# A change to a kernel

A Trainium2 kernel in raw Bass. Each change is traced through the code before it is run; then its result is given, and at the end why.

## The inputs

The reference program's inputs, by name, type and shape:

~~~text
x: float32 [8, 256, 256]
ctx_1024: float32 [8, 256, 256]
mask_BxS2_bf1: bool [8, 256]
L0_attn_w_cq: float32 [256, 96]
L0_attn_g_qnorm: float32 [96]
L0_attn_w_dq_nope: float32 [96, 512]
L0_attn_w_dq_rope: float32 [96, 1024]
L0_attn_w_ckv: float32 [256, 32]
L0_attn_g_kvnorm: float32 [32]
L0_attn_w_dk_nope: float32 [32, 512]
L0_attn_w_dv: float32 [32, 512]
L0_attn_w_krope: float32 [256, 64]
L0_attn_w_imp: float32 [256, 1]
L0_attn_w_selk: float32 [256, 1536]
L0_attn_w_selv: float32 [256, 512]
L0_attn_w_wink: float32 [256, 1536]
L0_attn_w_winv: float32 [256, 512]
L0_attn_w_gate: float32 [256, 3]
L0_attn_w_proj: float32 [512, 256]
L0_xattn_Wq: float32 [256, 256]
L0_xattn_bq: float32 [256]
L0_xattn_Wk: float32 [256, 256]
L0_xattn_bk: float32 [256]
L0_xattn_Wv: float32 [256, 256]
L0_xattn_bv: float32 [256]
L0_xattn_Wo: float32 [256, 256]
L0_xattn_bo: float32 [256]
L0_ffn_W1: float32 [8, 256, 1024]
L0_ffn_b1: float32 [8, 1024]
L0_ffn_W2: float32 [8, 1024, 256]
L0_ffn_b2: float32 [8, 256]
L0_ffn_Wr: float32 [256, 8]
L0_ffn_br: float32 [8]
~~~

## The kernel

This version passes the check below. Parts that the changes do not touch are left out, as marked.

~~~python
from contextlib import ExitStack
import numpy as np
import concourse.bass as bass
from concourse import mybir
F32 = mybir.dt.float32
F32R = mybir.dt.float32r
BF16 = mybir.dt.bfloat16
U8 = mybir.dt.uint8
ALU = mybir.AluOpType
ACT = mybir.ActivationFunctionType
AX = mybir.AxisListType.X
P = 128
NB, T, C = 8, 256, 256
NT = T // P
NC = C // P
NH = 16
HD = 32
QK = 3 * HD
HW = NH * HD
QL, KL = 96, 32
KEEP = 64
# ... lines 22 to 25 left out
NE, HID = 8, 1024
NTOK = NB * T
TILES = NTOK // P
# ... lines 29 to 33 left out
NCH = NTOK // CH
LOW = -3.0e38
MASK_FILL = -1.0e8
BREATHERS = (5, 9, 13)
HEAD_START = 2
VECTOR_TURNS = (0, 4, 8, 12)
ATT_SCALE = 1.0 / float(np.sqrt(np.float32(QK)))
X_SCALE = 1.0 / float(np.sqrt(np.float32(XD)))
LN_EPS, RMS_EPS = 1e-5, 1e-6
SEG = [(0, 0, 128, 128, 0, 0), (0, 128, 64, 0, 1, 1), (0, 192, 256, 0, 1, 2),
       (1, 0, 64, 0, 0, 1), (1, 64, 128, 128, 0, 2), (1, 192, 256, 0, 1, 0)]
# ... lines 45 to 51 stand in the diff
        eng.sem_inc(s, PRIMED)
class Signal:
    def __init__(self, sem, per, base=0):
        self.sem, self.per, self.base = sem, per, base
    def at(self, i, k):
        return i * self.per + (k + self.base)
# ... lines 58 to 61 left out
    def add(self, name, bank, ahead=False):
        assert ahead or not self.ahead.get(bank), (name, bank)
        self.place[name] = (bank, self.count.get(bank, 0), ahead)
        self.count[bank] = self.count.get(bank, 0) + 1
        self.ahead[bank] = self.ahead.get(bank, 0) + ahead
    def bank(self, name):
        return self.place[name][0]
    def full_sem(self, name):
        return self.full[self.bank(name)]
    def free_sem(self, name):
        return self.free[self.bank(name)]
# ... lines 73 to 76 left out
    def after(self, name, i):
        return self.before(name, i) + 1
    def turns(self, bank, i):
        return i * self.count[bank] + (self.ahead[bank] + PRIMED)
class Chain:
    def __init__(self, sem, per=0, i=0):
        self.sem, self.per, self.i, self.n = sem, per, i, 0
    def step(self):
        self.n += 1
        return self.sem
    def value(self):
# ... lines 88 to 93 stand in the diff
            next(side, None)
    for _ in side:
        pass
def block_plan(full, free):
    plan = BankPlan(full, free)
    for h in range(NH):
        for half in range(2):
            if h >= HEAD_START:
                plan.add(("s", h, half), f"S{2 * (h % 2) + half}")
        for half in range(2):
# ... lines 104 to 110 left out
    plan.add("x1T", "T0")
    plan.add("qx", "S0")
    n = 0
    for name in ("kxT", "qxT"):
        for t in range(NT):
            for g in range(2):
                plan.add((name, t, g), ("T0", "S1", "S0")[n % 3])
                n += 1
    for h in range(NH):
        plan.add(("sx", h), f"S{h % 2}")
# ... lines 121 to 127 stand in the diff
            ("q", 0, "a"), ("q", 0, "b"), ("q", 0, "n"), ("q", 0, "c"),
            ("q", 1, "a"), ("q", 1, "b"), ("q", 1, "n"), ("q", 1, "c"),
            ("v1", 0), "pos", ("v1", 1), "xsel", ("ks", "a"), ("ks", "b"), ("ks", "n"), "vs")):
        plan.add(name, f"S{2 + n % 2}", ahead=True)
    for n, name in enumerate((
# ... lines 133 to 136 left out
    for h in range(HEAD_START):
        for half in range(2):
            plan.add(("s", h, half), f"S{2 * (h % 2) + half}", ahead=True)
    return plan
def attention_block(nc, x2_rows, w):
    ctx = ExitStack()
    with ctx:
        def sb(name, shape, dt=F32):
            return ctx.enter_context(nc.sbuf_tensor(name, shape, dt))
        def sem(name):
            return ctx.enter_context(nc.semaphore(name))
        BANKS = ("S0", "S1", "S2", "S3", "T0", "T1", "O", "X")
        pst = {b: ctx.enter_context(nc.psum_tensor(f"ps_{b}", [P, 512], F32)) for b in BANKS}
        plan = block_plan({b: sem(f"full_{b}") for b in BANKS}, {b: sem(f"free_{b}") for b in BANKS})
        def ps(name):
# ... lines 152 to 163 stand in the diff
        wx_v = sb("wx_v", [P, NC, C])
        wx_o = sb("wx_o", [P, 4, C])
        rows = sb("rows", [P, 4, C])
        g_q = sb("g_q", [P, QL])
        g_kv = sb("g_kv", [P, KL])
        cs = sb("cs", [P, 2, NT, HD])
# ... lines 170 to 176 left out
        halves = sb("halves", [P, 4])
# ... lines 178 to 206 left out
        v1 = sb("v1_sb", [P, NT, HW])
# ... lines 208 to 227 stand in the diff
        rden = sb("rden", [P, 2, 6])
        oT = sb("oT", [P, 4, T])
        x1 = sb("x1", [P, NT, C])
        st = sb("st", [P, NT, 8])
        mv = sb("mv", [P, NT, 2])
        ve = sb("ve", [P, NT])
        rstd = sb("rstd", [P, NT])
# ... lines 235 to 244 left out
        x_in = Signal(sem("x_in"), 16)
        c_in = Signal(sem("ctx_in"), 48)
        first_sb = Signal(sem("first_sb"), 1)
        sumsq = Signal(sem("sumsq"), 1)
        rms_sb = Signal(sem("rms_sb"), 1)
        lat_sb = Signal(sem("lat_sb"), 1)
        gate_max = Signal(sem("gate_max"), 1)
        gate_exp = Signal(sem("gate_exp"), 1)
        gate_done = Signal(sem("gate_done"), 1)
        sel_sb = Signal(sem("sel_sb"), 1)
        pick_sb = Signal(sem("pick_sb"), 1)
        rope_in = Signal(sem("rope_in"), 5)
        rope_out = Signal(sem("rope_out"), 10, PRIMED)
        nope_sb = Signal(sem("nope_sb"), 7)
        ctx_turned = Signal(sem("ctx_turned"), 1)
        score_sb = Signal(sem("score_sb"), 2 * NH)
        exp_done = Signal(sem("exp_done"), 2 * NH)
        rden_sb = Signal(sem("rden_sb"), 2 * NH)
        prob_sb = Signal(sem("prob_sb"), 2 * NH)
        pv_done = Signal(sem("pv_done"), 2 * NH)
        xres_sb = Signal(sem("xres_sb"), 1)
        x2_sb = Signal(sem("x2_sb"), 1)
        x2_out = Signal(sem("x2_out"), 16, PRIMED)
        m_used = Signal(sem("mask_used"), 1)
        var_sb = Signal(sem("var_sb"), 2)
        rstd_sb = Signal(sem("rstd_sb"), 2)
        x1_sb = Signal(sem("x1_sb"), 1)
        x1b_sb = Signal(sem("x1b_sb"), 1)
        kx_part = Signal(sem("kx_part"), 1)
        qx_part = Signal(sem("qx_part"), 3)
        kx_sb = Signal(sem("kx_split"), 1)
        qx_sb = Signal(sem("qx_split"), 3)
# ... lines 277 to 292 left out
        def _(sp):
            n = 0
            def load(dst, src):
# ... lines 296 to 298 left out
                sp.dma_start(dst, src, allow_slow_non_contiguous=True).then_inc(signal, 16)
# ... lines 300 to 339 left out
            def turn(i, load_x):
# ... lines 341 to 345 left out
                if load_x:
# ... lines 347 to 350 left out
                    sp.dma_start(xin[:, :, :], x_rows[2:NB][i]).then_inc(x_in.sem, 16)
                sp.wait_ge(x2_sb.sem, x2_sb.at(i, 1))
                sp.sem_inc(s_pass, 1)
                sp.dma_start(x2_rows[i], x1[:, :, :]).then_inc(x2_out.sem, 16)
# ... lines 355 to 361 left out
            sp.wait_ge(x2_sb.sem, x2_sb.at(NB - 1, 1))
            sp.dma_start(x2_rows[NB - 1], x1[:, :, :]).then_inc(x2_out.sem, 16)
            sp.wait_ge(x2_out.sem, x2_out.at(NB, 0))
        @block.gpsimd
        def _(pool):
            prime(pool, [rope_out.sem])
            ch = Chain(s_const)
            pool.memset(wx_o[:, :, :], 0.0).then_inc(ch.step(), 1)
            pool.memset(ones[:, :], 1.0).then_inc(ch.step(), 1)
            pool.memset(vx[:, :, :], 0.0).then_inc(ch.step(), 1)
            pool.memset(halves[:, :], -0.5).then_inc(ch.step(), 1)
            pool.wait_ge(ch.sem, ch.value())
            pool.affine_select(out=ident[:, :], in_=ones[:, :], compare_op=ALU.is_equal, fill=0.0,
                               base=0, pattern=[[-1, P]], channel_multiplier=1).then_inc(ch.step(), 1)
            pool.affine_select(out=upper[:, :], in_=ones[:, :], compare_op=ALU.is_ge, fill=0.0,
                               base=0, pattern=[[1, P]], channel_multiplier=-1).then_inc(ch.step(), 1)
# ... lines 378 to 384 left out
            pool.affine_select(out=cmask[:, P:2 * P], in_=cmask[:, P:2 * P], compare_op=ALU.is_ge,
                               fill=LOW, base=0, pattern=[[-1, P]], channel_multiplier=1).then_inc(ch.step(), 1)
            for t in range(NT):
                pool.affine_select(out=tie[:, t, :], in_=tie[:, t, :], compare_op=ALU.is_gt,
                                   fill=0.0, base=P * t, pattern=[[-1, T]], channel_multiplier=1).then_inc(ch.step(), 1)
            assert ch.n == CONSTS
            pool.wait_ge(w_first_in, 16 * N_FIRST)
            def front(i):
                for _ in range(4):
                    yield
                pool.wait_ge(sumsq.sem, sumsq.at(i, 1))
                pool.tensor_tensor(rs[:, :], ss[:, :], halves[:, :], ALU.pow).then_inc(rms_sb.sem, 1)
                def rope_sums(u):
# ... lines 398 to 409 stand in the diff
                    if stage in (5, 7, 11, 13, 19):
                        rope_sums((5, 7, 11, 13, 19).index(stage))
                    yield
# ... lines 413 to 428 stand in the diff
                pool.tensor_tensor(rstd[:, :], ve[:, :], halves[:, 0:NT], ALU.pow).then_inc(rstd_sb.sem, 1)
                yield
                yield
                pool.wait_ge(plan.full_sem("x1T"), plan.after("x1T", i))
                pool.tensor_tensor(x1[:, :, :], x1[:, :, :],
                                   rows[:, 3:4, :].to_broadcast([P, NT, C]), ALU.add
                                   ).then_inc(x1b_sb.sem, 1)
                yield
# ... lines 437 to 443 stand in the diff
                for _ in range(3, 7):
                    yield
# ... lines 446 to 462 stand in the diff
                pass
        @block.scalar
        def _(act):
            act.wait_ge(s_absorb, 1)
            act.copy(w_q[:, 3, :], pst["S0"][0:QL, :]).then_inc(s_absorbed, 1)
            act.wait_ge(w_first_in, 16 * N_FIRST)
            act.wait_ge(s_const, CONSTS)
            def evacuate(i, name, dst, src, scale=None):
                act.wait_ge(plan.full_sem(name), plan.after(name, i))
                if scale is None:
                    ins = act.copy(dst, src)
                else:
                    ins = act.activation(dst, src, ACT.Copy, scale=scale)
                ins.then_inc(plan.free_sem(name), 1)
                return ins
            def front(i):
                def nope(u):
                    rows_, n = unit_rows(u)
# ... lines 481 to 509 left out
                act.activation(gl[:, 3:6], gl[:, 0:3], ACT.Exp, bias=gl[:, 6:7], scale=1.0 / T,
                               accum_out=gl[:, 7:8]).then_inc(gate_exp.sem, 1)
# ... lines 512 to 547 left out
                evacuate(i, "vs", vs[:, :], ps("vs")[0:KEEP, :], gate[0:KEEP, 1:2])
                yield
                yield
                evacuate(i, ("ksT", 0), kT[:, 0:8, 0:KEEP],
                         ps(("ksT", 0))[0:QK, :].rearrange("p (h t) -> p h t", h=8))
# ... lines 553 to 584 stand in the diff
                yield
                yield
                evacuate(i, "x1T", x1T[:, :, :], ps("x1T")[:, :].rearrange("p (c t) -> p c t", c=NC))
# ... lines 588 to 592 left out
                def split_turn(name, dst, t, g):
# ... lines 594 to 599 left out
                for part, (a, b) in enumerate(((1, 3), (4, 6), (7, 8))):
                    act.wait_ge(qx_part.sem, qx_part.at(i, part + 1))
                    act.copy(split[:, :, a:b, :],
                             split[:, :, a - 1:a, :].to_broadcast([P, NT * NH, b - a, XD])
# ... lines 604 to 606 left out
                split_turn("qxT", qxT, 1, 1)
# ... lines 608 to 617 stand in the diff
                def turn_probs_x(h):
                    if h in VECTOR_TURNS:
                        return
                    if h >= PT_SLOTS:
                        act.wait_ge(pv_done.sem, pv_done.at(i, NH + h - PT_SLOTS + 1))
                    evacuate(i, ("pxT", h), pTx[:, h % PT_SLOTS, :], ps(("pxT", h))[:, :])
                for h in range(NH + 4):
                    if 3 <= h < NH + 3:
# ... lines 626 to 642 stand in the diff
            dve.memset(pst["T1"][:, :], 0.0).then_inc(s_wide, 1)
            dve.wait_ge(w_first_in, 16 * N_FIRST)
            dve.wait_ge(s_const, CONSTS)
            def front(i):
                c = Chain(s_front, FRONT_STEPS, i)
                def rope_products(u, k):
                    rows_, n = unit_rows(u)
# ... lines 650 to 659 stand in the diff
                        if k == 1 and m == 0:
# ... lines 661 to 679 left out
                for t in range(NT):
                    dve.tensor_tensor_reduce(out=sq[:, 0:QL], in0=pa[:, t, 0:QL], in1=pa[:, t, 0:QL],
                                             scale=1.0, scalar=0.0, op0=ALU.mult, op1=ALU.add,
                                             accum_out=ss[:, t:t + 1]).then_inc(c.step(), 1)
                    dve.wait_ge(c.sem, c.value())
                    dve.tensor_tensor_reduce(out=sq[:, 0:KL], in0=pa[:, t, QL:QL + KL],
                                             in1=pa[:, t, QL:QL + KL],
                                             scale=1.0, scalar=0.0, op0=ALU.mult, op1=ALU.add,
                                             accum_out=ss[:, 2 + t:3 + t]).then_inc(c.step(), 1)
                    dve.wait_ge(c.sem, c.value())
                dve.tensor_scalar(ss[:, 0:2], ss[:, 0:2], 1.0 / QL, RMS_EPS, ALU.mult, ALU.add).then_inc(c.step(), 1)
# ... lines 691 to 707 left out
                dve.tensor_tensor(k1r[:, :, HD:2 * HD], ktmp[:, 0], ktmp[:, 2], ALU.subtract).then_inc(c.step(), 1)
# ... lines 709 to 744 left out
                dve.tensor_reduce(scol[:, :], cmp1[:, :, 0:P], AX, ALU.add).then_inc(c.step(), 1)
# ... lines 746 to 752 left out
                dve.tensor_tensor(cmp1[:, :, :], cmp1[:, :, :], cmp2[:, :, :], ALU.add).then_inc(c.step(), 1)
                dve.wait_ge(c.sem, c.value())
                dve.tensor_reduce(rank[:, :], cmp1[:, :, :], AX, ALU.add).then_inc(c.step(), 1)
# ... lines 756 to 790 left out
                                    ).then_inc(plan.free_sem(("ksT", 1)), 1)
# ... lines 792 to 802 stand in the diff
                    if n in (0, 3):
                        dve.wait_ge(plan.full_sem(f), plan.after(f, i))
                        dve.sem_inc(s_pass, 1)
                    a = SEG_AT[n]
                    ins = dve.tensor_tensor_reduce(
                        out=sm[:, h % 2, a:a + width], in0=ps(f)[:, off:off + width],
                        in1=cmask[:, m:m + width], scale=1.0, scalar=LOW, op0=ALU.add, op1=ALU.max,
                        accum_out=mx[:, h % 2, n:n + 1])
                    if n in (2, 5):
                        ins.then_inc(plan.free_sem(f), 1)
                dve.wait_ge(plan.free_sem(("s", h, 0)), plan.after(("s", h, 0), i))
# ... lines 814 to 834 stand in the diff
                dve.wait_ge(plan.full_sem(f), plan.after(f, i))
                dve.tensor_tensor(x1[:, :, :], ps(f)[:, :].rearrange("p (t c) -> p t c", t=NT),
                                  base[:, :, :], ALU.add).then_inc(plan.free_sem(f), 1)
                dve.wait_ge(plan.free_sem(f), plan.after(f, i))
                for t in range(NT):
                    dve.bn_stats(st[:, t, 0:6], x1[:, t, :]).then_inc(c.step(), 1)
                dve.wait_ge(c.sem, c.value())
                dve.sem_inc(s_pass, 1)
                for t in range(NT):
                    dve.bn_aggr(mv[:, t, :], st[:, t, 0:6]).then_inc(c.step(), 1)
                dve.wait_ge(c.sem, c.value())
                dve.tensor_scalar(ve[:, :], mv[:, :, 1:2].rearrange("p t o -> p (t o)"), LN_EPS, None,
                                  ALU.add).then_inc(var_sb.sem, 1)
            def normalise(i, k, done):
                dve.wait_ge(rstd_sb.sem, rstd_sb.at(i, k))
                for t in range(NT):
                    last = dve.tensor_scalar(x1[:, t, :], x1[:, t, :], mv[:, t, 0:1], rstd[:, t:t + 1],
                                             ALU.subtract, ALU.mult)
                last.then_inc(done.sem, 1)
            def cross(i, following):
# ... lines 855 to 861 left out
                dve.tensor_scalar(fill, mrow[:, :], 1.0, -MASK_FILL / X_SCALE,
                                  ALU.subtract, ALU.mult).then_inc(c.step(), 1)
# ... lines 864 to 879 left out
                dve.tensor_copy(split[:, :, 0, :], grouped(lin32)).then_inc(c.step(), 1)
                dve.wait_ge(c.sem, c.value())
                dve.tensor_tensor(grouped(rem), grouped(lin32), split[:, :, 0, :], ALU.subtract).then_inc(c.step(), 1)
# ... lines 883 to 885 left out
                dve.tensor_tensor(grouped(rem), grouped(rem), split[:, :, 1, :], ALU.subtract).then_inc(c.step(), 1)
# ... lines 887 to 911 left out
                dve.tensor_copy(split[:, :, 0, :], grouped(lin32)).then_inc(qx_part.sem, 1)
                dve.wait_ge(qx_part.sem, qx_part.at(i, 1))
                dve.tensor_tensor(grouped(rem), grouped(lin32), split[:, :, 0, :], ALU.subtract).then_inc(c.step(), 1)
# ... lines 915 to 917 left out
                dve.tensor_tensor(grouped(rem), grouped(rem), split[:, :, 3, :], ALU.subtract).then_inc(c.step(), 1)
# ... lines 919 to 924 left out
                def scores_x(h):
                    dve.wait_ge(exp_done.sem, exp_done.at(i, NH + h - 1))
# ... lines 927 to 929 left out
                    for q in range(NT):
                        ins = dve.tensor_tensor_reduce(
                            out=smx[:, h % 2, T * q:T * q + T], in0=ps(f)[:, T * q:T * q + T],
                            in1=fill, scale=1.0, scalar=LOW, op0=ALU.add, op1=ALU.max,
                            accum_out=mx[:, h % 2, q:q + 1])
                    ins.then_inc(plan.free_sem(f), 1)
                    dve.wait_ge(plan.free_sem(f), plan.after(f, i))
                    dve.tensor_scalar(nmx[:, h % 2, 0:NT], mx[:, h % 2, 0:NT], -X_SCALE, None, ALU.mult
                                      ).then_inc(score_sb.sem, 1)
                def turn_probs_x(h):
                    if h not in VECTOR_TURNS:
                        return
                    f = ("pxT", h)
                    dve.wait_ge(plan.full_sem(f), plan.after(f, i))
                    if h >= PT_SLOTS:
                        dve.wait_ge(pv_done.sem, pv_done.at(i, NH + h - PT_SLOTS + 1))
                    dve.tensor_copy(pTx[:, h % PT_SLOTS, :], ps(f)[:, :]).then_inc(plan.free_sem(f), 1)
                for h in range(NH + 4):
                    if h < NH:
                        scores_x(h)
                    if 1 <= h < NH + 1:
# ... lines 951 to 974 stand in the diff
                pass
        @block.tensor
        def _(pe):
            prime(pe, [*plan.full.values(), *plan.free.values()])
# ... lines 979 to 981 left out
            stage = pr[0:HD, :, :].rearrange("p a b -> p (a b)")
            for h in range(NH):
                last = mm(pst["S0"][0:QL, HD * h:HD * h + HD], stage[:, QL * h:QL * h + QL],
# ... lines 985 to 1004 left out
            def front(i):
                def turn_rows(u, groups):
                    kind, t = UNITS[u]
                    rows_, n = unit_rows(u)
# ... lines 1009 to 1012 left out
                    width = P if kind == "q" else QK
# ... lines 1014 to 1126 left out
            def scores(i, h):
                q0, q1 = (qT[:, h, P * q:P * q + P] for q in range(NT))
                A, B = ps(("s", h, 0)), ps(("s", h, 1))
                pe.wait_ge(plan.free_sem(("s", h, 0)), plan.before(("s", h, 0), i))
                mm(A[:, 0:P], q0, latT[:, 1, 0:P])
                mm(A[:, P:P + KEEP + T], q1[0:QK], kT[:, h, :]).then_inc(plan.full_sem(("s", h, 0)), 1)
# ... lines 1133 to 1148 stand in the diff
                            ((512, 0), (192, P), (448, 2 * P), (128, 3 * P)))):
                        f = ("pT", h, half)
                        pe.wait_ge(plan.free_sem(f), plan.before(f, i))
                        for n, (a, dst) in enumerate(blocks):
                            width = KEEP if half == 1 and n >= 2 else P
                            last = pe.transpose(ps(f)[0:width, dst:dst + P], p[:, a:a + width], ident[:, :])
                        last.then_inc(plan.full_sem(f), 1)
                def values(h0):
                    heads_ = range(h0, h0 + PAIR)
                    g = h0 // 4
                    if h0 % 4 == 0:
                        pe.wait_ge(plan.free_sem(("o", g)), plan.before(("o", g), i))
                    pe.wait_ge(plan.free_sem(("pT", h0 + PAIR - 1, 0)), plan.after(("pT", h0 + PAIR - 1, 0), i))
                    pe.wait_ge(plan.free_sem(("pT", h0 + PAIR - 1, 1)), plan.after(("pT", h0 + PAIR - 1, 1), i))
                    if h0 % 4 + PAIR == 4 and plan.bank(("o", g)) == "X":
                        pe.sem_inc(plan.full_sem(("o", g)), 1)
                    for piece in range(5):
                        for h in heads_:
                            j = h % 4
                            o = ps(("o", g))[HD * j:HD * j + HD, 0:T]
                            col = slice(HD * h, HD * h + HD)
                            q = pT[:, h % PT_SLOTS, :]
                            if piece == 0:
                                mm(o, v1[:, 0, col], q[:, 0:T], True, False)
                            elif piece == 1:
                                mm(o[:, P:T], v1[:, 1, col], q[:, T:T + P], False, False)
                            elif piece == 2:
                                mm(o[:, P:T], vw[:, 1, col], q[:, T + P:2 * T], False, False)
                            elif piece == 3:
# ... lines 1178 to 1191 stand in the diff
                last_heads = ("o" if name == "proj" else "ox", 3)
                pe.wait_ge(plan.free_sem(last_heads), plan.after(last_heads, i))
                for t in range(NT):
                    for g in range(4):
                        last = mm(ps(name)[:, T * t:T * t + C], oT[:, g, P * t:P * t + P], wo[:, g, :],
                                  g == 0, g == 3)
                last.then_inc(plan.full_sem(name), 1)
            def cross(i, following):
                project(i, "proj", w_proj)
                pe.wait_ge(c_in.sem, c_in.at(i, 48))
                last = transpose4(i, "ctxT", [(ps("ctxT")[:, T * c + P * t:T * c + P * t + P],
                                               cin[:, t, P * c:P * c + P])
# ... lines 1204 to 1206 left out
                def linear(name, src, wt):
# ... lines 1208 to 1246 left out
                    last.then_inc(plan.full_sem(f), 1)
# ... lines 1248 to 1254 stand in the diff
                    g = h0 // 4
                    if h0 % 4 == 0:
                        pe.wait_ge(plan.free_sem(("ox", g)), plan.before(("ox", g), i))
                    pe.wait_ge(plan.free_sem(("pxT", h0 + PAIR - 1)), plan.after(("pxT", h0 + PAIR - 1), i))
                    for k in range(NT):
                        for h in heads_:
                            j = h % 4
                            last = mm(ps(("ox", g))[HD * j:HD * j + HD, 0:T], vx[:, k, XD * h:XD * h + HD],
                                      pTx[:, h % PT_SLOTS, T * k:T * k + T], k == 0, k == NT - 1)
                            if k == NT - 1:
                                last.then_inc(pv_done.sem, 1)
                for h in range(NH + 4):
                    if h < NH:
                        scores_x(h)
                    if 3 <= h < NH + 3:
# ... lines 1270 to 1286 stand in the diff
                pass
def expert_block(nc, x2_rows, w, out):
    ctx = ExitStack()
    with ctx:
        def sb(name, shape, dt=F32):
            return ctx.enter_context(nc.sbuf_tensor(name, shape, dt))
        def sem(name):
            return ctx.enter_context(nc.semaphore(name))
# ... lines 1295 to 1309 left out
        plan = BankPlan({b: sem(f"exp_full_{b}") for b in BANKS}, {b: sem(f"exp_free_{b}") for b in BANKS})
# ... lines 1311 to 1333 left out
        rt = sb("route_t", [P, NE, TILES])
        rc = sb("route_now", [P, 2, TILES])
        half = sb("half2", [P, TILES])
# ... lines 1337 to 1341 left out
        ve = sb("ve2", [P, TILES])
        rstd = sb("rstd2", [P, TILES])
# ... lines 1344 to 1369 left out
        def _(sp):
# ... lines 1371 to 1398 left out
        def _(pool):
# ... lines 1400 to 1405 left out
            pool.affine_select(out=ident[:, :], in_=ident[:, :], compare_op=ALU.is_equal, fill=0.0,
                               base=0, pattern=[[-1, P]], channel_multiplier=1).then_inc(c.step(), 1)
            pool.affine_select(out=lower8[:, :, :], in_=lower8[:, :, :], compare_op=ALU.is_gt, fill=0.0,
                               base=0, pattern=[[1, NE], [-1, NE]], channel_multiplier=0).then_inc(c.step(), 1)
# ... lines 1410 to 1436 left out
        def _(act):
# ... lines 1438 to 1452 left out
            def turn(i, last):
                act.wait_ge(now_sb.sem, now_sb.at(i, 1))
                for s in range(STEPS):
                    for ht in range(NHT):
# ... lines 1457 to 1463 left out
                        ins = act.activation(h_sb[:, ht % 4, :], pst[plan.bank(f)][:, :], ACT.Relu,
                                             bias=b1c[:, s // NCH, ht:ht + 1])
# ... lines 1466 to 1468 left out
        def _(dve):
# ... lines 1470 to 1485 left out
            def sm(k):
# ... lines 1487 to 1597 left out
        def _(pe):
# ... lines 1599 to 1627 left out
                pe.wait_ge(pre.free_sem(("scores", j)), pre.after(("scores", j), 0))
# ... lines 1629 to 1652 left out
            def turn(i, last_turn):
# ... lines 1654 to 1669 left out
                def outputs(s):
                    e = s // NCH
                    pe.wait_ge(lo_sb.sem, lo_sb.at(i, NHT * s + NHT))
                    for tt in range(TT):
# ... lines 1674 to 1677 left out
                        for ht in range(NHT):
                            row = slice(C * (ht % 4), C * (ht % 4) + C)
# ... lines 1680 to 1695 left out
def _layouts(a):
    def heads(x, parts):
        return x.reshape(x.shape[0], NH, parts, HD).transpose(0, 2, 1, 3).reshape(x.shape[0], parts, HW)
# ... lines 1699 to 1701 left out
    at, xa, ff = "L0_attn_w_", "L0_xattn_", "L0_ffn_"
# ... lines 1703 to 1730 left out
~~~

## The check

Each version is built for the chip and then run in the instruction-level simulator with its race detector on. The run must end, and the outputs must be finite and agree with the reference within bounds. A version can fail by a data race, a semaphore race, a deadlock, NaN or inf, wrong values, a read of memory that it has not written, or a refusal by the build. The simulator fills memory that was never written with NaN and refuses most reads of bytes that still belong to an earlier tile. The race detector takes semaphore waits and drains, with what follows from them, as order. Queue order serves between TensorE's matmuls and transposes, except in the row-tile case below; on another engine it does not order a compute instruction's write after an earlier compute instruction's read, whatever the distance. It also counts as data races, when nothing orders them, two engines on one PSUM bank and 32-partition quadrant, reads included; two matmuls from different row tiles of one tiling mode into one bank and quadrant; and two Pool instructions in which different Q7 cores both read or both write the same 16 partitions, the cores being counted from each operand's start partition. A wait on an engine's compute instruction covers its earlier compute instructions. Most reads of SBUF or PSUM bytes last written under another tensor's name are refused, padding included.

## Change 1, to the kernel above

~~~diff
--- before.py
+++ after.py
@@ -45,7 +45,9 @@
 SEG_AT = [0, 128, 192, 448, 512, 640]
 SW = 896
 PT_SLOTS = 4
+PR_SLOTS = 4
 PAIR = 2
+CUT = 9
 PRIMED = 1
 def prime(eng, sems):
     for s in sems:
@@ -88,6 +90,8 @@
         return self.i * self.per + self.n
     def close(self):
         assert self.n == self.per, (self.n, self.per)
+def first_row(i):
+    return isinstance(i, int) and i == 0
 def interleave(main, side):
     for n, _ in enumerate(main):
         if n not in BREATHERS:
@@ -121,7 +125,7 @@
         plan.add(("pxT", h), "T0")
     for g in range(4):
         plan.add(("ox", g), "O")
-    plan.add("projx", "T0")
+    plan.add("projx", "O")
     for n, name in enumerate((
             "first", "imp", ("kw", 0, "a"), ("kw", 0, "b"), ("kw", 0, "n"), "gate",
             ("kw", 1, "a"), ("kw", 1, "b"), ("kw", 1, "n"), ("vw", 0), ("vw", 1),
@@ -152,12 +156,13 @@
             return pst[plan.bank(name)]
         w_first = sb("w_first", [P, NC, PA])
         w_imp = sb("w_imp", [P, NC, 1])
-        w_q = sb("w_q", [QL, 4, HW])
+        w_qd = sb("w_qd", [P, 4, HW])
+        w_q = w_qd[0:QL, :, :]
+        w_dv = w_qd[:, 0, :]
         w_kw = sb("w_kw", [P, NC, 3, HW])
         w_vw = sb("w_vw", [P, NC, HW])
         w_ks = sb("w_ks", [P, NC, 3, HW])
         w_vs = sb("w_vs", [P, NC, HW])
-        w_dv = sb("w_dv", [P, HW])
         w_proj = sb("w_proj", [P, 4, C])
         wx_q = sb("wx_q", [P, NC, C])
         wx_k = sb("wx_k", [P, NC, C])
@@ -208,20 +213,21 @@
         vw = sb("vw_sb", [P, NT, HW])
         vs = sb("vs_sb", [KEEP, HW])
         sm = sb("sm", [P, 2, SW])
-        pr = sb("pr", [P, 3, SW])
+        pr = sb("pr", [P, PR_SLOTS, SW])
         pT = sb("pT_sb", [P, PT_SLOTS, 1024])
-        sm_flat, pr_flat, pT_flat = (b.rearrange("p a b -> p (a b)") for b in (sm[:, :, :], pr[:, :, :], pT[:, :, :]))
-        smx = sm_flat[:, 0:2 * NT * T].rearrange("p (k n) -> p k n", k=2)
-        prx = pr_flat[:, 0:3 * NT * T].rearrange("p (k n) -> p k n", k=3)
+        smx, prx = sm[:, :, 0:NT * T], pr[:, :, 0:NT * T]
+        fill = sm[:, 1, NT * T:NT * T + T]
+        pT_flat = pT[:, :, :].rearrange("p a b -> p (a b)")
         pTx = pT_flat[:, 0:PT_SLOTS * NT * T].rearrange("p (k n) -> p k n", k=PT_SLOTS)
-        cmp1 = sm_flat[:, 2 * NT * T:3 * NT * T].rearrange("p (t n) -> p t n", t=NT)
-        lin32 = cmp1
+        lin32 = sb("lin32", [P, NT, C])
+        cmp1 = lin32
         rem = sb("rem", [P, NT, C])
         cmp2 = rem
-        fill = sm_flat[:, 3 * NT * T:3 * NT * T + T]
-        rt = [pr_flat[:, 3 * NT * T:3 * NT * T + HW], pr_flat[:, 3 * NT * T + HW:3 * NT * T + 2 * HW],
-              pT_flat[:, PT_SLOTS * NT * T:PT_SLOTS * NT * T + HW],
-              pT_flat[:, PT_SLOTS * NT * T + HW:PT_SLOTS * NT * T + 2 * HW]]
+        def rot_part(k, n):
+            if k < 2:
+                return pr[0:n, 2 * k:2 * k + 2, NT * T:NT * T + HW // 2].rearrange("p a (h d) -> p a h d", d=HD)
+            at = PT_SLOTS * NT * T + (k - 2) * HW
+            return pT_flat[0:n, at:at + HW].rearrange("p (a h d) -> p a h d", a=2, d=HD)
         mx = sb("mx", [P, 2, 6])
         nmx = sb("nmx", [P, 2, 6])
         den = sb("den", [P, 2, 6])
@@ -398,12 +404,13 @@
                     rows_, n = unit_rows(u)
                     if u >= 2:
                         pool.wait_ge(plan.full_sem(last_turn(u - 2)), plan.after(last_turn(u - 2), i))
-                    r = [b[0:n].rearrange("p (h d) -> p h d", h=NH) for b in rt]
+                    r = [rot_part(k, n) for k in range(4)]
+                    halves_ = rows_.rearrange("p (a h) d -> p a h d", a=2)
                     pool.wait_ge(rope_in.sem, rope_in.at(i, u + 1))
-                    pool.tensor_tensor(rows_[:, :, HD:2 * HD], r[0], r[2], ALU.subtract
+                    pool.tensor_tensor(halves_[:, :, :, HD:2 * HD], r[0], r[2], ALU.subtract
                                        ).then_inc(rope_out.sem, 1)
                     pool.wait_ge(plan.free_sem(unit_fill(u, "b")), plan.after(unit_fill(u, "b"), i))
-                    pool.tensor_tensor(rows_[:, :, 2 * HD:3 * HD], r[1], r[3], ALU.add
+                    pool.tensor_tensor(halves_[:, :, :, 2 * HD:3 * HD], r[1], r[3], ALU.add
                                        ).then_inc(rope_out.sem, 1)
                 yield
                 for stage in range(5, 20):
@@ -413,16 +420,20 @@
             def normalise(i, h):
                 pool.wait_ge(rden_sb.sem, rden_sb.at(i, h + 1))
                 for n, (half, off, width, m, q, br) in enumerate(SEG):
-                    p_ = pr[:, h % 3, SEG_AT[n]:SEG_AT[n] + width]
+                    p_ = pr[:, h % PR_SLOTS, SEG_AT[n]:SEG_AT[n] + width]
                     last = pool.tensor_tensor(p_, p_, rden[:, h % 2, n:n + 1].to_broadcast([P, width]),
                                               ALU.mult)
                 last.then_inc(prob_sb.sem, 1)
+            def head_step(i, k):
+                if 1 <= k < NH + 1:
+                    normalise(i, k - 1)
             def heads(i):
-                for h in range(1, NH):
-                    normalise(i, h)
-                    if h >= NH - 2:
+                for k in range(CUT, NH):
+                    head_step(i, k)
+                    if k >= NH - 1:
                         yield
-                for _ in range(3):
+                head_step(i, NH)
+                for _ in range(4):
                     yield
             def cross(i, following):
                 pool.wait_ge(var_sb.sem, var_sb.at(i, 1))
@@ -437,7 +448,7 @@
                 def normalise_x(h):
                     pool.wait_ge(rden_sb.sem, rden_sb.at(i, NH + h + 1))
                     for q in range(NT):
-                        p_ = prx[:, h % 3, T * q:T * q + T]
+                        p_ = prx[:, h % PR_SLOTS, T * q:T * q + T]
                         last = pool.tensor_tensor(p_, p_, rden[:, h % 2, q:q + 1].to_broadcast([P, T]),
                                                   ALU.mult)
                     last.then_inc(prob_sb.sem, 1)
@@ -446,17 +457,23 @@
                 for h in range(NH + 3):
                     if 1 <= h < NH + 1:
                         normalise_x(h - 1)
+                    if following is not None and h >= NH:
+                        head_step(following, h - NH)
                     yield
-                if following is not None:
-                    normalise(following, 0)
-                pool.wait_ge(var_sb.sem, var_sb.at(i, 2))
-                pool.tensor_tensor(rstd[:, :], ve[:, :], halves[:, 0:NT], ALU.pow).then_inc(rstd_sb.sem, 1)
+                for k in range(3, CUT):
+                    if following is not None:
+                        head_step(following, k)
+                    if k == 6:
+                        pool.wait_ge(var_sb.sem, var_sb.at(i, 2))
+                        pool.tensor_tensor(rstd[:, :], ve[:, :], halves[:, 0:NT], ALU.pow
+                                           ).then_inc(rstd_sb.sem, 1)
             def row(i, following):
                 yield from heads(i)
                 yield from cross(i, following)
             for _ in front(0):
                 pass
-            normalise(0, 0)
+            for k in range(CUT):
+                head_step(0, k)
             with pool.Fori(0, NB - 1) as i:
                 interleave(row(i, i + 1), front(i + 1))
             for _ in row(NB - 1, None):
@@ -553,32 +570,39 @@
             def heads_out(i, name, g):
                 act.wait_ge(pv_done.sem, pv_done.at(i, 4 * g + 4 + (NH if name == "ox" else 0)))
                 act.copy(oT[:, g, :], ps((name, g))[:, 0:T]).then_inc(plan.free_sem((name, g)), 1)
+            def exps(i, h):
+                act.wait_ge(score_sb.sem, score_sb.at(i, h + 1))
+                if h >= PR_SLOTS:
+                    act.wait_ge(plan.full_sem(("pT", h - PR_SLOTS, 1)), plan.after(("pT", h - PR_SLOTS, 1), i))
+                elif not first_row(i):
+                    f = ("pxT", NH + h - PR_SLOTS)
+                    act.wait_ge(plan.full_sem(f), plan.after(f, i - 1))
+                for n, (half, off, width, m, q, br) in enumerate(SEG):
+                    a = SEG_AT[n]
+                    last = act.activation(pr[:, h % PR_SLOTS, a:a + width], sm[:, h % 2, a:a + width], ACT.Exp,
+                                          bias=nmx[:, h % 2, n:n + 1], scale=ATT_SCALE,
+                                          accum_out=den[:, h % 2, n:n + 1])
+                last.then_inc(exp_done.sem, 1)
+            def turn_probs(i, h):
+                f = ("pT", h, 1)
+                if h >= PT_SLOTS:
+                    act.wait_ge(pv_done.sem, pv_done.at(i, h - PT_SLOTS + 1))
+                elif h < 2 and not first_row(i):
+                    act.wait_ge(pv_done.sem, pv_done.at(i, 2 * h - 2))
+                evacuate(i, f, pT[:, h % PT_SLOTS, 512:1024], ps(f)[:, :])
+            def head_step(i, k):
+                if 3 <= k < NH + 3:
+                    turn_probs(i, k - 3)
+                if k < NH:
+                    exps(i, k)
+                if k >= 4 and (k - 4) % 4 == 3:
+                    heads_out(i, "o", (k - 4) // 4)
             def heads(i):
-                def exps(h):
-                    act.wait_ge(score_sb.sem, score_sb.at(i, h + 1))
-                    if h >= 3:
-                        act.wait_ge(plan.full_sem(("pT", h - 3, 1)), plan.after(("pT", h - 3, 1), i))
-                    for n, (half, off, width, m, q, br) in enumerate(SEG):
-                        a = SEG_AT[n]
-                        last = act.activation(pr[:, h % 3, a:a + width], sm[:, h % 2, a:a + width], ACT.Exp,
-                                              bias=nmx[:, h % 2, n:n + 1], scale=ATT_SCALE,
-                                              accum_out=den[:, h % 2, n:n + 1])
-                    last.then_inc(exp_done.sem, 1)
-                def turn_probs(h):
-                    f = ("pT", h, 1)
-                    if h >= PT_SLOTS:
-                        act.wait_ge(pv_done.sem, pv_done.at(i, h - PT_SLOTS + 1))
-                    evacuate(i, f, pT[:, h % PT_SLOTS, 512:1024], ps(f)[:, :])
-                for h in range(NH + 4):
-                    if 3 <= h < NH + 3:
-                        turn_probs(h - 3)
-                    if h < NH:
-                        exps(h)
-                    if h >= 4 and (h - 4) % 4 == 3:
-                        heads_out(i, "o", (h - 4) // 4)
-                    if h >= NH - 1:
+                for k in range(CUT, NH + 4):
+                    head_step(i, k)
+                    if k >= NH - 1:
                         yield
-            def cross(i):
+            def cross(i, following):
                 act.wait_ge(ctx_turned.sem, ctx_turned.at(i, 1))
                 act.copy(cT[:, :, :], ps("ctxT")[:, :].rearrange("p (c t) -> p c t", c=NC)
                          ).then_inc(plan.free_sem("ctxT"), 1)
@@ -608,10 +632,11 @@
                 yield
                 def exps_x(h):
                     act.wait_ge(score_sb.sem, score_sb.at(i, NH + h + 1))
-                    if h >= 3:
-                        act.wait_ge(plan.full_sem(("pxT", h - 3)), plan.after(("pxT", h - 3), i))
+                    if h >= PR_SLOTS:
+                        f = ("pxT", h - PR_SLOTS)
+                        act.wait_ge(plan.full_sem(f), plan.after(f, i))
                     for q in range(NT):
-                        last = act.activation(prx[:, h % 3, T * q:T * q + T], smx[:, h % 2, T * q:T * q + T],
+                        last = act.activation(prx[:, h % PR_SLOTS, T * q:T * q + T], smx[:, h % 2, T * q:T * q + T],
                                               ACT.Exp, bias=nmx[:, h % 2, q:q + 1], scale=X_SCALE,
                                               accum_out=den[:, h % 2, q:q + 1])
                     last.then_inc(exp_done.sem, 1)
@@ -626,17 +651,25 @@
                         turn_probs_x(h - 3)
                     if h < NH:
                         exps_x(h)
-                    if h >= 4 and (h - 4) % 4 == 3:
+                    if following is not None and h >= NH:
+                        head_step(following, h - NH)
+                    if h in (7, 11, 15):
                         heads_out(i, "ox", (h - 4) // 4)
                     yield
-            def row(i):
+                heads_out(i, "ox", 3)
+                if following is not None:
+                    for k in range(4, CUT):
+                        head_step(following, k)
+            def row(i, following):
                 yield from heads(i)
-                yield from cross(i)
+                yield from cross(i, following)
             for _ in front(0):
                 pass
+            for k in range(CUT):
+                head_step(0, k)
             with act.Fori(0, NB - 1) as i:
-                interleave(row(i), front(i + 1))
-            for _ in row(NB - 1):
+                interleave(row(i, i + 1), front(i + 1))
+            for _ in row(NB - 1, None):
                 pass
         @block.vector
         def _(dve):
@@ -650,10 +683,11 @@
                     t = UNITS[u][1]
                     f = unit_fill(u, "ab"[k])
                     dve.wait_ge(plan.full_sem(f), plan.after(f, i))
-                    src = ps(f)[0:n, :].rearrange("p (h d) -> p h d", h=NH)
+                    src = ps(f)[0:n, :].rearrange("p (a h d) -> p a h d", a=2, d=HD)
                     for m in range(2):
-                        table = cs[0:n, m if k == 0 else 1 - m, t:t + 1, :].to_broadcast([n, NH, HD])
-                        dst = rt[2 * k + m][0:n].rearrange("p (h d) -> p h d", h=NH)
+                        table = cs[0:n, m if k == 0 else 1 - m, t:t + 1, :].unsqueeze(1).to_broadcast(
+                            [n, 2, NH // 2, HD])
+                        dst = rot_part(2 * k + m, n)
                         if k == 0:
                             dve.wait_ge(rope_out.sem, rope_out.at(i, 2 * u - 1 + m if u else 0))
                         ins = dve.tensor_tensor(dst, src, table, ALU.mult)
@@ -792,11 +826,11 @@
                 c.close()
             def denominators(i, h, k, n):
                 dve.wait_ge(exp_done.sem, exp_done.at(i, k + 1))
-                if k >= 2:
+                if k >= 2 or not first_row(i):
                     dve.wait_ge(prob_sb.sem, prob_sb.at(i, k - 1))
                 dve.reciprocal(rden[:, h % 2, 0:n], den[:, h % 2, 0:n]).then_inc(rden_sb.sem, 1)
             def scores(i, h):
-                if h >= 2:
+                if h >= 2 or not first_row(i):
                     dve.wait_ge(exp_done.sem, exp_done.at(i, h - 1))
                 for n, (half, off, width, m, q, br) in enumerate(SEG):
                     f = ("s", h, half)
@@ -814,21 +848,25 @@
                 dve.wait_ge(plan.free_sem(("s", h, 1)), plan.after(("s", h, 1), i))
                 dve.tensor_scalar(nmx[:, h % 2, :], mx[:, h % 2, :], -ATT_SCALE, None, ALU.mult
                                   ).then_inc(score_sb.sem, 1)
+            def turn_probs(i, h):
+                f = ("pT", h, 0)
+                dve.wait_ge(plan.full_sem(f), plan.after(f, i))
+                if h >= PT_SLOTS:
+                    dve.wait_ge(pv_done.sem, pv_done.at(i, h - PT_SLOTS + 1))
+                elif h < 2 and not first_row(i):
+                    dve.wait_ge(pv_done.sem, pv_done.at(i, 2 * h - 2))
+                dve.tensor_copy(pT[:, h % PT_SLOTS, 0:512], ps(f)[:, :]).then_inc(plan.free_sem(f), 1)
+            def head_step(i, k):
+                if k < NH:
+                    scores(i, k)
+                if 1 <= k < NH + 1:
+                    denominators(i, k - 1, k - 1, 6)
+                if 3 <= k < NH + 3:
+                    turn_probs(i, k - 3)
             def heads(i):
-                def turn_probs(h):
-                    f = ("pT", h, 0)
-                    dve.wait_ge(plan.full_sem(f), plan.after(f, i))
-                    if h >= PT_SLOTS:
-                        dve.wait_ge(pv_done.sem, pv_done.at(i, h - PT_SLOTS + 1))
-                    dve.tensor_copy(pT[:, h % PT_SLOTS, 0:512], ps(f)[:, :]).then_inc(plan.free_sem(f), 1)
-                for h in range(NH + 3):
-                    if HEAD_START <= h < NH:
-                        scores(i, h)
-                    if 2 <= h < NH + 1:
-                        denominators(i, h - 1, h - 1, 6)
-                    if h >= 3:
-                        turn_probs(h - 3)
-                    if h >= NH - 1:
+                for k in range(CUT, NH + 3):
+                    head_step(i, k)
+                    if k >= NH - 1:
                         yield
                 yield
             def residual_stats(i, c, f, base):
@@ -951,24 +989,25 @@
                         denominators(i, h - 1, NH + h - 1, NT)
                     if 3 <= h < NH + 3:
                         turn_probs_x(h - 3)
-                    if following is not None and NH < h <= NH + HEAD_START:
-                        dve.wait_ge(exp_done.sem, exp_done.at(i, 2 * NH))
-                        scores(following, h - NH - 1)
+                    if following is not None and h >= NH:
+                        head_step(following, h - NH)
                     yield
-                if following is not None:
-                    denominators(following, 0, 0, 6)
-                dve.wait_ge(x1b_sb.sem, x1b_sb.at(i, 1))
-                residual_stats(i, c, "projx", x1)
-                normalise(i, 2, x2_sb)
+                for k in range(4, CUT):
+                    if following is not None:
+                        head_step(following, k)
+                    if k == 6:
+                        dve.wait_ge(x1b_sb.sem, x1b_sb.at(i, 1))
+                        residual_stats(i, c, "projx", x1)
+                    if k == 8:
+                        normalise(i, 2, x2_sb)
                 c.close()
             def row(i, following):
                 yield from heads(i)
                 yield from cross(i, following)
             for _ in front(0):
                 pass
-            for h in range(HEAD_START):
-                scores(0, h)
-            denominators(0, 0, 0, 6)
+            for k in range(CUT):
+                head_step(0, k)
             with dve.Fori(0, NB - 1) as i:
                 interleave(row(i, i + 1), front(i + 1))
             for _ in row(NB - 1, None):
@@ -1133,16 +1172,16 @@
                 pe.wait_ge(plan.free_sem(("s", h, 1)), plan.before(("s", h, 1), i))
                 mm(B[:, 0:KEEP + P], q0[0:QK], kT[:, h, 0:KEEP + P])
                 mm(B[:, KEEP + P:KEEP + P + T], q1, latT[:, 1, :]).then_inc(plan.full_sem(("s", h, 1)), 1)
-            def head_start(i, h):
+            def head_scores(i, h):
                 if h == 0:
                     pe.wait_ge(plan.free_sem(("qT", 1, 3)), plan.after(("qT", 1, 3), i))
                     pe.wait_ge(plan.free_sem(("qT", 1, 2)), plan.after(("qT", 1, 2), i))
                     pe.wait_ge(plan.free_sem(("ksT", 1)), plan.after(("ksT", 1), i))
                     pe.wait_ge(plan.free_sem(("ksT", 0)), plan.after(("ksT", 0), i))
                 scores(i, h)
-            def heads(i):
+            def head_step(i, k):
                 def turn_probs(h):
-                    p = pr[:, h % 3, :]
+                    p = pr[:, h % PR_SLOTS, :]
                     pe.wait_ge(prob_sb.sem, prob_sb.at(i, h + 1))
                     for half, blocks in enumerate((
                             ((0, 0), (640, P), (768, 2 * P), (320, 3 * P)),
@@ -1178,14 +1217,16 @@
                                 mm(o, vw[:, 0, col], q[:, 2 * T:3 * T], False, False)
                             else:
                                 mm(o, vs[:, col], q[0:KEEP, 3 * T:4 * T], False, True).then_inc(pv_done.sem, 1)
-                for h in range(NH + 4):
-                    if HEAD_START <= h < NH:
-                        scores(i, h)
-                    if 3 <= h < NH + 3:
-                        turn_probs(h - 3)
-                    if h >= 4 and (h - 4) % PAIR == PAIR - 1:
-                        values(h - 4 - (PAIR - 1))
-                    if h >= NH:
+                if k < NH:
+                    head_scores(i, k)
+                if 3 <= k < NH + 3:
+                    turn_probs(k - 3)
+                if k >= 4 and (k - 4) % PAIR == PAIR - 1:
+                    values(k - 4 - (PAIR - 1))
+            def heads(i):
+                for k in range(CUT, NH + 4):
+                    head_step(i, k)
+                    if k >= NH:
                         yield
             def project(i, name, wo):
                 pe.wait_ge(plan.free_sem(name), plan.before(name, i))
@@ -1248,7 +1289,7 @@
                 def turn_probs_x(h):
                     pe.wait_ge(prob_sb.sem, prob_sb.at(i, NH + h + 1))
                     transpose4(i, ("pxT", h), [(ps(("pxT", h))[:, T * k + P * q:T * k + P * q + P],
-                                             prx[:, h % 3, T * q + P * k:T * q + P * k + P])
+                                             prx[:, h % PR_SLOTS, T * q + P * k:T * q + P * k + P])
                                             for k in range(NT) for q in range(NT)], ident[:, :])
                 def values_x(h0):
                     heads_ = range(h0, h0 + PAIR)
@@ -1270,17 +1311,21 @@
                         turn_probs_x(h - 3)
                     if h >= 4 and (h - 4) % PAIR == PAIR - 1:
                         values_x(h - 4 - (PAIR - 1))
-                    if following is not None and NH <= h < NH + HEAD_START:
-                        head_start(following, h - NH)
+                    if following is not None and h >= NH:
+                        head_step(following, h - NH)
                     yield
-                project(i, "projx", wx_o)
+                for k in range(4, CUT):
+                    if k == 5:
+                        project(i, "projx", wx_o)
+                    if following is not None:
+                        head_step(following, k)
             def row(i, following):
                 yield from heads(i)
                 yield from cross(i, following)
             for _ in front(0):
                 pass
-            for h in range(HEAD_START):
-                head_start(0, h)
+            for k in range(CUT):
+                head_step(0, k)
             with pe.Fori(0, NB - 1) as i:
                 interleave(row(i, i + 1), front(i + 1))
             for _ in row(NB - 1, None):
~~~

### Trace

1. The hunks in order.
- Constants: `PR_SLOTS = 4`, `CUT = 9`, and `first_row`.
- Plan: `projx` moves from bank T0 to bank O.
- Weights: `w_q` and `w_dv` become views of `w_qd`.
- Buffers: `pr` has four slots. `smx`, `prx` and `fill` are re-viewed per slot, `lin32` has its own tensor, and `rt` becomes `rot_part`.
- Pool: rope operands become 4-D, and `normalise` follows `head_step`, running up to k = 8 ahead.
- ACT: `exps`, `turn_probs` and `heads_out` move into `head_step`, and `row` takes `following`.
- DVE: rope products are reshaped, waits reach into the previous row, and `residual_stats(..., "projx", ...)` sits at k = 6.
- PE: `head_step`, with `project(i, "projx", wx_o)` at k = 5.

2. `PR_SLOTS`. `pr` is [128, 4, 896] fp32, 14336 bytes per partition, 3584 more than before. `lin32` adds 2048 and the removed `w_dv` tensor returns 2048. The growth is 3584 bytes. Most of the other tensors are left out, so no total can be formed.

3. `w_q` covers partitions 0..95 of all four planes, and `w_dv` is plane 0 over 128 partitions. Do they overwrite each other? They share plane 0 on partitions 0..95. The latent width QL + KL = 128 suggests that `w_dv` may use only 96..127, but its load and its matmul are left out. This stays undecided.

4. Views. `smx` is columns 0..511 of each `sm` slot, and `fill` is slot 1, columns 512..767. The next row's `scores(following, 1)` overwrites `fill` at h = 17. The last `scores_x(15)` read it at h = 15, and its `dve.wait_ge(plan.free_sem(f), plan.after(f, i))` covers that read. This closes.

5. `rot_part(0)` takes `pr` slots 0 and 1, columns 512..767, and `rot_part(1)` takes the same columns of slots 2 and 3. Each is 2 x 256 = 512 values, equal to HW. `prx` stops at column 511, so the cross probabilities do not meet them. Parts 2 and 3 start at `pT_flat` 2048 and 2560, past `pTx`, which ends at 2048. The operands are four-dimensional with matching shape [n, 2, 8, 32]. The cosine table gets its two broadcast axes by `unsqueeze(1).to_broadcast`. These close.

6. Does `exps(following, 0)` overwrite `pr` slot 0 too early? The wait is for `("pxT", 12)` full in row i. Head 12 was the last user of `prx` slot 0. Heads 1, 2 and 3 wait for 13, 14 and 15. `den` slot 0 is protected by `score_sb`: DVE issues `denominators` for cross head 14 at h = 15 and `scores(following, 0)` at h = 16, and a wait on that later DVE instruction covers the earlier ones. This closes.

7. `turn_probs` for h = 0 waits `pv_done.at(i, -2)` = 32i - 2. That is 14 of the 16 cross heads, through head 13. `pT` slot 0 is `pTx` slots 0 and 1, last read by heads 12 and 13. For h = 1 the value 32i covers heads 14 and 15, whose slots are in `pT` slot 1. This closes.

8. `scores(following, 0)` waits `exp_done.at(i+1, -1)`, the 31st exponential of the row, so cross head 14 has left `sm` slot 0. For h = 1 it is the 32nd. In row 0, heads 0 and 1 skip the wait, as nothing preceded them. `denominators` uses `prob_sb.at(i, k - 1)` likewise: -1 and 0 reach Pool's cross heads 14 and 15. This closes.

9. Bank O free side. `project` waits `plan.free_sem(name)` for the fill before `projx`, which is `("ox", 3)`. ACT frees it in `heads_out(i, "ox", 3)` after its loop. ACT's `pv_done` wait there is met by PE `values_x(14)` at h = 19. Before that call, ACT has done `head_step(following, 0..3)`, including `turn_probs(following, 0)`, which PE feeds at h = 19. PE then runs step 4 and reaches `project` at k = 5. This side closes.

10. Bank O full side. DVE reads the product after
`dve.wait_ge(plan.full_sem(f), plan.after(f, i))` with f = "projx". What value is asked? `add` gives each fill an index in its bank, and `after` is `before + 1`. The line defining `before` is left out, but its spacing is fixed by use: each `("ox", g)` fill gives one `free_sem` increment in `heads_out`, and `values_x` waits `before(("ox", g), i)` for successive fills. `turns` likewise scales by `count[bank]` and adds `PRIMED`. The four `ox` fills precede `projx`, so its index is at least 4. In row 0 `after` is at least 4 + 1 + 1 = 6 with the prime.

11. Who increments `full_O`? `prime(pe, [*plan.full.values(), ...])` gives 1. In `values_x` the final matmul has `last.then_inc(pv_done.sem, 1)` and nothing on `full_sem`. In `values` the last piece increments `pv_done`, and the only full increment is
`if h0 % 4 + PAIR == 4 and plan.bank(("o", g)) == "X": pe.sem_inc(plan.full_sem(("o", g)), 1)`.
That serves bank X only. ACT reads `o` and `ox` by `pv_done`, so they need no full count of their own. Finally `project` adds 1. After the row-0 projection `full_O` is 2, against a demand of at least 6. Any `("o", g)` fill in bank O only raises the demand.

12. Does a later increment rescue the wait? The next `projx` increment comes from PE in row 1. DVE stopped at k = 6 never does `scores(1, 7)` and the rest, so `score_sb` stops, then ACT's `exps`, Pool's `normalise` and PE's `turn_probs`. PE cannot reach the next cross projection. Even without that stall, the count gains one per row while the demand gains at least five. The old placement was in T0, where `transpose4` fills such as `pxT` have full waits by both readers, so T0's count advanced per fill.

13. A second possible cycle: if `("o", 0)` lies in bank O, PE's `values(0)` at k = 5 waits for `projx` free. DVE gives that only after `head_step(following, 6)`, whose `scores(6)` needs a PE step after `values(0)`. The bank of `("o", 0)` is left out, so this is only possible.

14. Remaining places. Pool's `rstd` at k = 6 waits for `var_sb.at(i, 2)`, which comes after the blocked DVE wait, so Pool also stops there. The x2 store waits for `x2_sb`, which `normalise(i, 2, x2_sb)` no longer reaches. No printed path leaves a race before this point.

15. Weighing. The full count of bank O is met first and is independent of schedule: in row 0 DVE waits for at least 6 while 2 is all that arrives. The possible cycle of step 13 ends the same way. The aliasing of `w_dv` is undecided and weaker. The forecast is a hang in the first row's cross residual, with the reservation that some omitted line could advance `full_O`.

Verdict before the run: it deadlocks (chance of passing: 7 in 100).

### Result

The version deadlocked.

~~~text
DeadlockException: Deadlock detected!
simulate(): machine quiescent with 17 timeline(s) still parked — deadlock:
  Core 0: PE waits for ACT, ACT waits for DVE, DVE waits for PE.
  The program has branches, so an instruction said to be still to come may never run.
  Core 0: PE is stuck at I-5172 (Matmult, kernel.py:1193): free_T0 (Sem112) is 41 and must be >= 42. ACT I-998 (TensorCopy, kernel.py:490) adds 1 on each pass of its loop, and ACT is stuck in that loop at I-1399; 65 more instructions would add to it.
  Core 0: ACT is 
~~~

## Trying a fix

Steps 10 and 11 found it: DVE cannot pass the projx wait on full_O. PE, stuck in turn_probs at free_T0 41 against 42, likely lacks DVE's next pT evacuation; ACT I-998 is another adder. Each O fill, ox and possibly o, must count.

~~~diff
--- before.py
+++ after.py
@@ -1200,5 +1200,5 @@
                     pe.wait_ge(plan.free_sem(("pT", h0 + PAIR - 1, 0)), plan.after(("pT", h0 + PAIR - 1, 0), i))
                     pe.wait_ge(plan.free_sem(("pT", h0 + PAIR - 1, 1)), plan.after(("pT", h0 + PAIR - 1, 1), i))
-                    if h0 % 4 + PAIR == 4 and plan.bank(("o", g)) == "X":
+                    if h0 % 4 + PAIR == 4:
                         pe.sem_inc(plan.full_sem(("o", g)), 1)
                     for piece in range(5):
@@ -1298,4 +1298,6 @@
                         pe.wait_ge(plan.free_sem(("ox", g)), plan.before(("ox", g), i))
                     pe.wait_ge(plan.free_sem(("pxT", h0 + PAIR - 1)), plan.after(("pxT", h0 + PAIR - 1), i))
+                    if h0 % 4 + PAIR == 4:
+                        pe.sem_inc(plan.full_sem(("ox", g)), 1)
                     for k in range(NT):
                         for h in heads_:
~~~

Each o and ox group now adds one to its bank's full count, and project supplies the last count that DVE needs. Later fills of O first wait for projx to be freed, after DVE's wait, so their increments should not race. PE passing values(0) makes step 13's cycle unlikely. Left-out fills, the w_dv alias and the longer overlap of rows could still hide a second fault. Chance of passing: 74 in 100.

The patched version deadlocked.

~~~text
DeadlockException: Deadlock detected!
simulate(): machine quiescent with 17 timeline(s) still parked — deadlock:
  Core 0: DVE waits for PE, PE waits for ACT, ACT waits for DVE.
  The program has branches, so an instruction said to be still to come may never run.
  Core 0: DVE is stuck at I-2941 (TensorTensor, kernel.py:874): full_O (Sem106) is 8 and must be >= 9. PE I-3944 (EventSemaphore, just before kernel.py:1019) adds 1 on each pass of its loop, and PE is stuck in that loop at I-5178; 13 more instructions would add to it.
~~~

### A second try, on top of the first

The first try's cause was right, but its patch fell short. DVE still waits at kernel.py:874, and full_O is 8 against 9. The prime, four ox groups, projx and likely two o groups make 8. PE's stuck index rose from 5172 to 5178, which fits four ox and two o increments. A demand of 9 means eight fills up to projx, so one O fill adds nothing. It is likely ctxT: ACT reads it after ctx_turned, not after a full count, and its bank line is left out. Moving projx to O made DVE the reader that needs this count. The repair must add one per row for ctxT on PE. Beside c_in's wait, it follows the o groups, whose wait for free_O puts it after DVE's previous projx wait.

~~~diff
--- before.py
+++ after.py
@@ -1241,4 +1241,5 @@
                 project(i, "proj", w_proj)
                 pe.wait_ge(c_in.sem, c_in.at(i, 48))
+                pe.sem_inc(plan.full_sem("ctxT"), 1)
                 last = transpose4(i, "ctxT", [(ps("ctxT")[:, T * c + P * t:T * c + P * t + P],
                                                cin[:, t, P * c:P * c + P])
~~~

With ctxT counted, row 0 should give 9 on full_O before DVE reads projx, and each later row should add eight. The projection's own increment is last, so the early ctxT count cannot release DVE too soon. If ctxT lies in another bank or is counted already, the wait stays short or another bank runs ahead. An unseen later race also weighs against it. Chance of passing: 80 in 100.

The patched version passed the check.

The run confirms that `full_O` now reaches what DVE asks for; the patched version was not run on a chip. The patch cures the fault and keeps the change whole. That `ctxT` is the missing fill and that two `o` groups lie in bank O were readings of left-out lines; the pass supports them without showing them. The two hunks of the first try ran together and fell short; the `ctxT` line did not run without them.

## Why change 1 failed

A wait on a bank's counted full semaphore asks for one increment per earlier fill, so every fill of that bank must give one; this follows from `after` and `count` in the plan. Before the change `projx` sat in T0, where the `pxT` fills raise the full semaphore once each, and the `ox` fills in bank O were read through `pv_done`.

The unreachable count comes from the code, and a chip would wait for ever too (not run): the Trainium skill's page on debugging hangs lists unsatisfiable semaphore waits as a cause.

The trace in hindsight. The forecast was right. Steps 10 to 12 decided it, and they hold: at least 6 asked of `full_O`, 2 supplied. The second run shows a demand of 9, so the bank had more uncounted fills than the four `ox` groups.

Step 10 rested on the left-out line of `before`, and the 2 in step 11 assumed that `proj` is outside bank O.

Step 13's possible cycle through `("o", 0)` in bank O does not occur in the patched version, whose order of `project`, `values` and `residual_stats` is unchanged. The doubts of step 2 (space) and step 3 (`w_dv` sharing `w_q`) also close for the check, as the patch leaves those buffers alone; the omitted load and matmul remain unseen.

To carry over. When a fill moves to another PSUM bank and its reader waits on that bank's counted full semaphore, count which earlier fills of the new bank really increment it; fills signalled only through another semaphore such as `pv_done` leave the count short.
